# Moving the high-part rounding of some expert hidden units from ScalarE to GpSimd in the MoE tail loop

A Trainium2 kernel in raw Bass, reviewed for correctness before it was run.

## The reference

~~~python
import numpy as np
import jax
import jax.numpy as jnp
def _softmax(x, axis=-1):
    return jax.nn.softmax(x, axis=axis)
def _gelu(x):
    return jax.nn.gelu(x, approximate=True)
def _silu(x):
    return jax.nn.silu(x)
def _sigmoid(x):
    return jax.nn.sigmoid(x)
def _layernorm(x, axis=-1, eps=1e-05):
    m = jnp.mean(x, axis=axis, keepdims=True)
    v = jnp.var(x, axis=axis, keepdims=True)
    return (x - m) / jnp.sqrt(v + eps)
def _scatter_add(tgt, idx, src, axis=0):
    return tgt.at[idx].add(src)
def _segment_sum(src, seg, n):
    return jax.ops.segment_sum(src, seg, n)
kernel_name = 'mk_lm_tower_d1_tok_ids256_r4_a0cb89'
def setup_inputs(seed: int=0):
    np.random.seed(seed)
    _w = jnp.asarray
    def _rec_inputs():
        import jax
        import jax.numpy as jnp
        _rk = jax.random.key(seed)
        x = jax.random.randint(jax.random.fold_in(_rk, 1), (8, 512), 0, 64, jnp.int32)
        return x
    x = _rec_inputs()
    def _L0_tok_setup():
        import jax, jax.numpy as jnp
        import numpy as np
        D_MODEL = 128
        N_LAYERS = 4
        VOCAB = 64
        SEQ = 512
        BATCH = 8
        EPS = 1e-05
        def _ln(x, g, b):
            mu = jnp.mean(x, axis=-1, keepdims=True)
            var = jnp.mean(jnp.square(x - mu), axis=-1, keepdims=True)
            return (x - mu) * jax.lax.rsqrt(var + EPS) * g + b
        def _fast_memory(x, mask, W_upd, b_upd, W_f, b_f, decay_param):
            decay = jax.nn.sigmoid(decay_param[0])
            u = jnp.einsum('bsd,de->bse', x, W_upd) + b_upd
            u_t = jnp.swapaxes(u, 0, 1)
            m_t = jnp.swapaxes(mask, 0, 1)[..., None]
            def step(mem, inp):
                u_i, msk = inp
                new = decay * mem + u_i
                mem = msk * new + (1.0 - msk) * mem
                return (mem, mem)
            mem0 = jnp.zeros((x.shape[0], x.shape[2]), x.dtype)
            _, mems = jax.lax.scan(step, mem0, (u_t, m_t))
            mems = jnp.swapaxes(mems, 0, 1)
            return jnp.einsum('bsd,de->bse', mems, W_f) + b_f
        key = jax.random.key(seed)
        ks = jax.random.split(key, 16)
        d, dff = (D_MODEL, 4 * D_MODEL)
        s = 0.02
        inp = {'tokens': jax.random.randint(ks[0], (BATCH, SEQ), 0, VOCAB, dtype=jnp.int64), 'emb': jax.random.normal(ks[1], (VOCAB, d), jnp.float32) * s, 'W_upd': jax.random.normal(ks[2], (d, d), jnp.float32) * s, 'b_upd': jnp.zeros((d,), jnp.float32), 'W_f': jax.random.normal(ks[3], (d, d), jnp.float32) * s, 'b_f': jnp.zeros((d,), jnp.float32), 'decay_param': jnp.zeros((1,), jnp.float32), 'norm_g': jnp.ones((d,), jnp.float32), 'norm_b': jnp.zeros((d,), jnp.float32), 'cms_ln_g': jnp.ones((N_LAYERS, d), jnp.float32), 'cms_ln_b': jnp.zeros((N_LAYERS, d), jnp.float32), 'cms_W1': jax.random.normal(ks[4], (N_LAYERS, d, dff), jnp.float32) * s, 'cms_b1': jnp.zeros((N_LAYERS, dff), jnp.float32), 'cms_W2': jax.random.normal(ks[5], (N_LAYERS, dff, d), jnp.float32) * s, 'cms_b2': jnp.zeros((N_LAYERS, d), jnp.float32), 'head_W': jax.random.normal(ks[6], (d, VOCAB), jnp.float32) * s, 'head_b': jnp.zeros((VOCAB,), jnp.float32)}
        return inp
    _L0_tok_all = _L0_tok_setup()
    _L0_tok_in = {k: v for k, v in _L0_tok_all.items() if k in ('emb', 'W_upd', 'b_upd', 'W_f', 'b_f', 'decay_param', 'norm_g', 'norm_b', 'cms_ln_g', 'cms_ln_b', 'cms_W1', 'cms_b1', 'cms_W2', 'cms_b2', 'head_W', 'head_b')}
    del _L0_tok_all
    def _L0_attn_setup():
        import jax, jax.numpy as jnp
        import numpy as np
        DIM = 64
        HEADS = 4
        DIM_HEAD = 32
        NUM_MEM = 4
        HIDDEN = HEADS * DIM_HEAD
        SCALE = DIM_HEAD ** (-0.5)
        def rmsnorm(x, g):
            n = jnp.linalg.norm(x, axis=-1, keepdims=True)
            return x / jnp.maximum(n, 1e-12) * g * x.shape[-1] ** 0.5
        key = jax.random.key(seed)
        ks = jax.random.split(key, 8)
        B, N = (4, 4096)
        return {'x': jax.random.normal(ks[0], (B, N, DIM), jnp.float32), 't': jax.random.normal(ks[1], (B,), jnp.float32), 'w_qkv': jax.random.normal(ks[2], (DIM, 3 * HIDDEN), jnp.float32) * 0.02, 'mem_kv': jax.random.normal(ks[3], (2, HEADS, DIM_HEAD, NUM_MEM), jnp.float32), 'w_out': jax.random.normal(ks[4], (HIDDEN, DIM), jnp.float32) * 0.02, 'b_out': jnp.zeros((DIM,), jnp.float32), 'g_out': jnp.ones((DIM,), jnp.float32), 'g_pre': jnp.ones((DIM,), jnp.float32)}
    _L0_attn_all = _L0_attn_setup()
    _L0_attn_in = {k: v for k, v in _L0_attn_all.items() if k in ('t', 'w_qkv', 'mem_kv', 'w_out', 'b_out', 'g_out', 'g_pre')}
    del _L0_attn_all
    def _L0_ffn_setup():
        import jax, jax.numpy as jnp
        import numpy as np
        E = 8
        K = 2
        D = 64
        H = 128
        DOUT = 64
        EPS = 1e-05
        key = jax.random.key(seed)
        ks = jax.random.split(key, 9)
        s = 0.02
        return {'x': jax.random.normal(ks[0], (4, 2048, D), jnp.float32), 'gamma': 1.0 + 0.05 * jax.random.normal(ks[1], (D,), jnp.float32), 'beta': 0.05 * jax.random.normal(ks[2], (D,), jnp.float32), 'Wr': 0.01 * jax.random.normal(ks[3], (D, E), jnp.float32), 'br': jnp.zeros((E,), jnp.float32), 'W1': s * jax.random.normal(ks[4], (E, D, H), jnp.float32), 'b1': s * jax.random.normal(ks[5], (E, H), jnp.float32), 'W2': s * jax.random.normal(ks[6], (E, H, DOUT), jnp.float32), 'b2': s * jax.random.normal(ks[7], (E, DOUT), jnp.float32)}
    _L0_ffn_all = _L0_ffn_setup()
    _L0_ffn_in = {k: v for k, v in _L0_ffn_all.items() if k in ('gamma', 'beta', 'Wr', 'br', 'W1', 'b1', 'W2', 'b2')}
    del _L0_ffn_all
    return {'x': x, 'L0_tok_emb': _L0_tok_in['emb'], 'L0_tok_W_upd': _L0_tok_in['W_upd'], 'L0_tok_b_upd': _L0_tok_in['b_upd'], 'L0_tok_W_f': _L0_tok_in['W_f'], 'L0_tok_b_f': _L0_tok_in['b_f'], 'L0_tok_decay_param': _L0_tok_in['decay_param'], 'L0_tok_norm_g': _L0_tok_in['norm_g'], 'L0_tok_norm_b': _L0_tok_in['norm_b'], 'L0_tok_cms_ln_g': _L0_tok_in['cms_ln_g'], 'L0_tok_cms_ln_b': _L0_tok_in['cms_ln_b'], 'L0_tok_cms_W1': _L0_tok_in['cms_W1'], 'L0_tok_cms_b1': _L0_tok_in['cms_b1'], 'L0_tok_cms_W2': _L0_tok_in['cms_W2'], 'L0_tok_cms_b2': _L0_tok_in['cms_b2'], 'L0_tok_head_W': _L0_tok_in['head_W'], 'L0_tok_head_b': _L0_tok_in['head_b'], 'L0_attn_t': _L0_attn_in['t'], 'L0_attn_w_qkv': _L0_attn_in['w_qkv'], 'L0_attn_mem_kv': _L0_attn_in['mem_kv'], 'L0_attn_w_out': _L0_attn_in['w_out'], 'L0_attn_b_out': _L0_attn_in['b_out'], 'L0_attn_g_out': _L0_attn_in['g_out'], 'L0_attn_g_pre': _L0_attn_in['g_pre'], 'L0_ffn_gamma': _L0_ffn_in['gamma'], 'L0_ffn_beta': _L0_ffn_in['beta'], 'L0_ffn_Wr': _L0_ffn_in['Wr'], 'L0_ffn_br': _L0_ffn_in['br'], 'L0_ffn_W1': _L0_ffn_in['W1'], 'L0_ffn_b1': _L0_ffn_in['b1'], 'L0_ffn_W2': _L0_ffn_in['W2'], 'L0_ffn_b2': _L0_ffn_in['b2']}
def reference(x, L0_tok_emb, L0_tok_W_upd, L0_tok_b_upd, L0_tok_W_f, L0_tok_b_f, L0_tok_decay_param, L0_tok_norm_g, L0_tok_norm_b, L0_tok_cms_ln_g, L0_tok_cms_ln_b, L0_tok_cms_W1, L0_tok_cms_b1, L0_tok_cms_W2, L0_tok_cms_b2, L0_tok_head_W, L0_tok_head_b, L0_attn_t, L0_attn_w_qkv, L0_attn_mem_kv, L0_attn_w_out, L0_attn_b_out, L0_attn_g_out, L0_attn_g_pre, L0_ffn_gamma, L0_ffn_beta, L0_ffn_Wr, L0_ffn_br, L0_ffn_W1, L0_ffn_b1, L0_ffn_W2, L0_ffn_b2):
    import jax
    import jax.numpy as jnp
    def _L0_tok_ref(tokens, emb, W_upd, b_upd, W_f, b_f, decay_param, norm_g, norm_b, cms_ln_g, cms_ln_b, cms_W1, cms_b1, cms_W2, cms_b2, head_W, head_b):
        import jax, jax.numpy as jnp
        import numpy as np
        D_MODEL = 128
        N_LAYERS = 4
        VOCAB = 64
        SEQ = 512
        BATCH = 8
        EPS = 1e-05
        def _ln(x, g, b):
            mu = jnp.mean(x, axis=-1, keepdims=True)
            var = jnp.mean(jnp.square(x - mu), axis=-1, keepdims=True)
            return (x - mu) * jax.lax.rsqrt(var + EPS) * g + b
        def _fast_memory(x, mask, W_upd, b_upd, W_f, b_f, decay_param):
            decay = jax.nn.sigmoid(decay_param[0])
            u = jnp.einsum('bsd,de->bse', x, W_upd) + b_upd
            u_t = jnp.swapaxes(u, 0, 1)
            m_t = jnp.swapaxes(mask, 0, 1)[..., None]
            def step(mem, inp):
                u_i, msk = inp
                new = decay * mem + u_i
                mem = msk * new + (1.0 - msk) * mem
                return (mem, mem)
            mem0 = jnp.zeros((x.shape[0], x.shape[2]), x.dtype)
            _, mems = jax.lax.scan(step, mem0, (u_t, m_t))
            mems = jnp.swapaxes(mems, 0, 1)
            return jnp.einsum('bsd,de->bse', mems, W_f) + b_f
        mask = (tokens != 0).astype(emb.dtype)
        x = emb[tokens]
        x = x + _fast_memory(x, mask, W_upd, b_upd, W_f, b_f, decay_param)
        x = _ln(x, norm_g, norm_b)
        for i in range(N_LAYERS):
            h = _ln(x, cms_ln_g[i], cms_ln_b[i])
            h = jax.nn.gelu(jnp.einsum('bsd,df->bsf', h, cms_W1[i]) + cms_b1[i], approximate=False)
            h = jnp.einsum('bsf,fd->bsd', h, cms_W2[i]) + cms_b2[i]
            x = x + h
        return jnp.einsum('bsd,dv->bsv', x, head_W) + head_b
    def _L0_attn_ref(x, t, w_qkv, mem_kv, w_out, b_out, g_out, g_pre):
        import jax, jax.numpy as jnp
        import numpy as np
        DIM = 64
        HEADS = 4
        DIM_HEAD = 32
        NUM_MEM = 4
        HIDDEN = HEADS * DIM_HEAD
        SCALE = DIM_HEAD ** (-0.5)
        def rmsnorm(x, g):
            n = jnp.linalg.norm(x, axis=-1, keepdims=True)
            return x / jnp.maximum(n, 1e-12) * g * x.shape[-1] ** 0.5
        b, n, c = x.shape
        xn = rmsnorm(x, g_pre)
        qkv = xn @ w_qkv
        q, k, v = jnp.split(qkv, 3, axis=-1)
        def to_heads(z):
            return z.reshape(b, n, HEADS, DIM_HEAD).transpose(0, 2, 3, 1)
        q, k, v = map(to_heads, (q, k, v))
        mk = jnp.broadcast_to(mem_kv[0], (b, HEADS, DIM_HEAD, NUM_MEM))
        mv = jnp.broadcast_to(mem_kv[1], (b, HEADS, DIM_HEAD, NUM_MEM))
        k = jnp.concatenate([mk, k], axis=-1)
        v = jnp.concatenate([mv, v], axis=-1)
        q = jax.nn.softmax(q, axis=-2) * SCALE
        k = jax.nn.softmax(k, axis=-1)
        context = jnp.einsum('bhdn,bhen->bhde', k, v)
        out = jnp.einsum('bhde,bhdn->bhen', context, q)
        out = out.transpose(0, 3, 1, 2).reshape(b, n, HIDDEN)
        out = rmsnorm(out @ w_out + b_out, g_out)
        return out + x
    def _L0_ffn_ref(x, gamma, beta, Wr, br, W1, b1, W2, b2):
        import jax, jax.numpy as jnp
        import numpy as np
        E = 8
        K = 2
        D = 64
        H = 128
        DOUT = 64
        EPS = 1e-05
        mu = jnp.mean(x, axis=-1, keepdims=True)
        var = jnp.mean(jnp.square(x - mu), axis=-1, keepdims=True)
        xn = (x - mu) * jax.lax.rsqrt(var + EPS) * gamma + beta
        logits = jnp.einsum('bsd,de->bse', xn, Wr) + br
        top_vals, top_idx = jax.lax.top_k(logits, K)
        w = jax.nn.softmax(top_vals, axis=-1)
        w_full = jnp.einsum('bsk,bske->bse', w, jax.nn.one_hot(top_idx, E, dtype=w.dtype))
        y = jnp.zeros(x.shape[:-1] + (DOUT,), x.dtype)
        for e in range(E):
            h = jax.nn.gelu(jnp.einsum('bsd,dh->bsh', xn, W1[e]) + b1[e], approximate=False)
            y_e = jnp.einsum('bsh,hd->bsd', h, W2[e]) + b2[e]
            y = y + y_e * w_full[..., e, None]
        return y
    h = _L0_tok_ref(x, L0_tok_emb, L0_tok_W_upd, L0_tok_b_upd, L0_tok_W_f, L0_tok_b_f, L0_tok_decay_param, L0_tok_norm_g, L0_tok_norm_b, L0_tok_cms_ln_g, L0_tok_cms_ln_b, L0_tok_cms_W1, L0_tok_cms_b1, L0_tok_cms_W2, L0_tok_cms_b2, L0_tok_head_W, L0_tok_head_b)
    h = h + _L0_attn_ref(_layernorm(h, axis=-1), L0_attn_t, L0_attn_w_qkv, L0_attn_mem_kv, L0_attn_w_out, L0_attn_b_out, L0_attn_g_out, L0_attn_g_pre)
    h = h + _L0_ffn_ref(_layernorm(h, axis=-1), L0_ffn_gamma, L0_ffn_beta, L0_ffn_Wr, L0_ffn_br, L0_ffn_W1, L0_ffn_b1, L0_ffn_W2, L0_ffn_b2)
    return h
_drawn_inputs = setup_inputs
def setup_inputs(seed=0):
    import zlib
    import numpy as np
    out = dict(_drawn_inputs(seed))
    spreads = {'L0_tok_b_upd': (0.0, 0.1),
     'L0_tok_b_f': (0.0, 0.1),
     'L0_tok_norm_g': (1.0, 0.2),
     'L0_tok_norm_b': (0.0, 0.1),
     'L0_tok_cms_ln_g': (1.0, 0.6),
     'L0_tok_cms_ln_b': (0.0, 0.8),
     'L0_tok_cms_b1': (0.0, 0.1),
     'L0_tok_cms_b2': (0.0, 0.1),
     'L0_tok_head_b': (0.0, 0.1),
     'L0_attn_b_out': (0.0, 0.1),
     'L0_attn_g_out': (1.0, 0.2),
     'L0_attn_g_pre': (1.0, 0.6),
     'L0_ffn_br': (0.0, 1.331)}
    factors = {'L0_tok_W_upd': 6.573,
     'L0_attn_mem_kv': 8.0,
     'L0_ffn_gamma': 8.0,
     'L0_ffn_beta': 8.0,
     'L0_ffn_Wr': 4.211,
     'L0_ffn_W1': 5.876,
     'L0_ffn_b1': 8.0,
     'L0_ffn_W2': 5.302,
     'L0_ffn_b2': 20.973}
    for name, (base, spread) in spreads.items():
        noise = np.random.default_rng([zlib.crc32(name.encode()), seed]).standard_normal(out[name].shape)
        drawn = base * np.exp(spread * noise) if base else spread * noise
        out[name] = jnp.asarray(drawn.astype(out[name].dtype))
    for name, factor in factors.items():
        out[name] = (out[name] * factor).astype(out[name].dtype)
    return out
~~~

## The kernel before

This version passed the check below.

Parts that the change does not touch are left out, as marked.

~~~python
import concourse.bass as bass
from concourse import mybir
from contextlib import ExitStack
fp32 = mybir.dt.float32
fp32r = mybir.dt.float32r
i32 = mybir.dt.int32
u32 = mybir.dt.uint32
ALU = mybir.AluOpType
ACT = mybir.ActivationFunctionType
AX = mybir.AxisListType
P = 128
B, S, V = 8, 512, 64
NT = S // P
D, L = 128, 4
F = 4 * D // P
D2 = 64
HEADS, DH, NMEM = 4, 32, 4
E = 8
EPS = 1e-5
FREE = 1
SKEW = 4
LEAD = 6
GATES_AT = (4, 8, 20, 26, 32, 46, 54)
REPEATS = 3
FILLERS = (3, 3, 0, 1, 2, 1, 0, 2)
AHEAD = 5
SPREAD_BY_PE = 3
HALF = B // 2
HEAD_BANK = (7, 6)
HIDDEN_BANK = (4, 0)
EARLY_HEADS = 5
FIRST_LAP = -B - 1
W1_BANK = (0, 5, 4, 5)
POOL_ROWS = (3, 4, 5, 7)
W2_ORDER = (3, 0, 1, 2)
TOKC = B
C_BUPD, C_BF, C_NG, C_NB = 0, 1, 2, 3
C_LNG, C_LNB, C_B2 = 4, 8, 12
C_B1 = 16
C_GPRE, C_GAMMA, C_BETA = 32, 33, 34
C_EB1 = 35
C_MK = 43
NCOL = 47
R_HEADB, R_BOUT, R_GOUT, R_BR, R_DECAY = 0, 64, 128, 192, 200
NROW = 201
K_ID, K_CEN, K_BLK, K_II, K_BACK8, K_VOC, K_SEL, K_HALF = 0, 128, 256, 384, 448, 456, 457, 465
NCON = 466
LO_BY_DVE = (0, 2, 4, 6)
UNITS = B * E
WHOLE = (E + 3, 2 * E + 3)
WHOLE_EXPERTS = (3,)
ALONE = (UNITS - 2, UNITS - 1)
def place_in(n):
    return n if n < 4 else 2 * n - 4
def place_ffn(j):
    return 2 * j + 5 if j < 3 else B + j
def q_bank(b):
    return 6 if b < 7 else 1
def product_bank(b):
    return 7 if b < 7 else 5
def ez_bank(b):
    return 6 if b < 4 else 1
def logits_bank(p):
    return 1 if p else 6
def gates_bank(b):
    return 1 if b else 2
GROUPS = ((0, 4), (4, 2), (6, 2))
GROUP_OF = (0, 0, 0, 0, 1, 1, 2, 2)
def spread_bank(n):
    return (2, 3)[n % 2] if n < 2 * E else (2, 3, 5)[(n - 2 * E + 2) % 3]
def last_use(n, bank_of):
    return max((k for k in range(n) if bank_of(k) == bank_of(n) and not alone(k)), default=None)
def whole(n):
    return n in WHOLE
def alone(n):
    return n in ALONE
def alone_before(n):
    return sum(alone(k) for k in range(n))
def gated(n):
    return sum(not alone(k) for k in range(n))
def split(n):
    return not whole(n) and not alone(n)
def rounded(n):
    return sum(split(k) for k in range(n))
def lo_by_dve(n):
    return split(n) and (n % E in LO_BY_DVE or n == UNITS - 3)
def ends_row(n):
    return all(alone(k) for k in range(n + 1, (n // E + 1) * E))
def units_by_dve(n):
    return sum(lo_by_dve(k) for k in range(n))
class Own:
    def __init__(self, engine, semaphore):
        self.engine, self.semaphore, self.n = engine, semaphore, 0
    def inc(self, instruction):
        instruction.then_inc(self.semaphore, 1)
        self.n += 1
        return self.n
    def wait(self, value):
        self.engine.wait_ge(self.semaphore, value)
def build(nc, tok_in, emb_in, wupd_in, wf_in, w1_in, w2_in, headw_in, cols_in, rows_in, cons_in,
          wqkv_in, wout_in, memv_in, wr_in, ew1_in, ew2_in, eb2_in, out_hbm):
    ctx = ExitStack()
    with ctx:
        def sb(name, shape, dt=fp32):
            return ctx.enter_context(nc.sbuf_tensor(name, shape, dt))
        def sem(name):
            return ctx.enter_context(nc.semaphore(name))
        x = sb("x", [P, B, S])
        w_all = sb("w_all", [P, L, 2, F, 2, P])
        hid = sb("hid", [P, 2, F, S])
        hid_hi = sb("hid_hi", [P, 2, F, S], fp32r)
        hid_lo = sb("hid_lo", [P, 2, F, S], fp32r)
        xn = sb("xn", [P, 2, S])
        xn_hi = sb("xn_hi", [P, 2, S], fp32r)
        xn_lo = sb("xn_lo", [P, 2, S], fp32r)
        hh = sb("hh", [P, 2, B, NT * D2])
        cols = sb("cols", [P, NCOL])
        rows = sb("rows", [P, NROW])
        cons = sb("cons", [P, NCON])
# ... lines 120 to 190 left out
        KEXP = S + NMEM
        roots_hbm = nc.dram_tensor("roots", (4, P * NT), fp32).ap()
# ... lines 193 to 210 left out
        R = B * NT
# ... lines 212 to 223 left out
        NHG, NSLOT = 8, 6
        hw_hi = weights_space[:, 5120:5120 + NSLOT * S].bitcast(fp32r)
        y_sb = scratch[:, 5:7, :]
        def hg(s):
            return hid[:, 0, s, :] if s < 4 else x[:, s - 2, :]
        def hw(s):
            return hid[:, 1, s, :] if s < 4 else x[:, s - 4, :]
        def hw_lo(s):
            if s < 4:
                return (xn_hi, xn_lo)[s // 2][:, s % 2, :]
            return weights_space[:, 4096 + (s - 4) * S:4096 + (s - 3) * S].bitcast(fp32r)
        ps = ctx.enter_context(nc.psum_tensor("ps", [P, 8, 512], fp32))
        bank = [ps[:, n, :] for n in range(8)]
        YB, TB, BB = 4, 6, 7
        def parts_of_row(b):
            return (slice(0, S),) if b < B - 1 else (slice(0, S // 2), slice(S // 2, S))
        def sum_bank(b, k):
            return bank[6 + b % 2] if b < B - 1 else bank[6 * k]
        ld = {n: sem("ld_" + n) for n in
              ("cons", "cols", "rows", "emb", "wupd", "wf", "w1", "w2", "headw", "wqkv", "wout",
# ... lines 244 to 260 left out
        onehot_dve, onehot_pool = sem("onehot_dve"), sem("onehot_pool")
        decay_done, looked_up = sem("decay_done"), sem("looked_up")
        decay_copied, scanned, pre_ready = sem("decay_copied"), sem("scanned"), sem("pre_ready")
        x_t, stats_ready, rstd_ready = sem("x_transposed"), sem("stats_ready"), sem("rstd_ready")
        rstd_stored, rstd_loaded = sem("rstd_stored"), sem("rstd_loaded")
        rstd_bc, normed, x_ready = sem("rstd_broadcast"), sem("normed"), sem("x_ready")
        x0_ready, memory_looked_up = sem("x0_ready"), sem("memory_looked_up")
        xhi_ready, xlo_ready = sem("xhi_ready"), sem("xlo_ready")
        mm1_done, gelu_done = sem("mm1_done"), sem("gelu_done")
        hhi_ready, hlo_ready, mm2_done = sem("hhi_ready"), sem("hlo_ready"), sem("mm2_done")
        head_done, h0_ready, mv0_ready = sem("head_done"), sem("h0_ready"), sem("mv0_ready")
        sr_ready, xc_ready = sem("sr_ready"), sem("xc_ready")
        z_ready, zhi_ready, zlo_ready = sem("z_ready"), sem("zhi_ready"), sem("zlo_ready")
        res_ready = sem("residual_ready")
        z_t, zt_ready = sem("z_transposed"), sem("zt_ready")
        k_done, qv_done = sem("k_done"), sem("qv_done")
        kmax_ready, kexp_ready, v_ready = sem("kmax_ready"), sem("kexp_ready"), sem("v_ready")
        qsub_ready, qexp_ready, qn_ready = sem("qsub_ready"), sem("qexp_ready"), sem("qn_ready")
        k_t, kt_ready, q_t, qt_ready = sem("k_t"), sem("kt_ready"), sem("q_t"), sem("qt_ready")
        ctx_done, ctm_ready, m_done, m_ready = (sem("ctx_done"), sem("ctm_ready"), sem("m_done"),
                                                sem("m_ready"))
        o_done, osq_ready, osum_ready, r2_ready = (sem("o_done"), sem("osq_ready"), sem("osum_ready"),
                                                   sem("r2_ready"))
        h1_ready, mv1_ready, s1_ready = sem("h1_ready"), sem("mv1_ready"), sem("s1_ready")
        ez_ready, ezhi_ready, ezlo_ready = sem("ez_ready"), sem("ezhi_ready"), sem("ezlo_ready")
        ez_t, ezt_ready, eza_ready = sem("ez_t"), sem("ezt_ready"), sem("eza_ready")
        logits_taken = sem("logits_taken")
        router_done, gap_ready, gate_tanh = sem("router_done"), sem("gap_ready"), sem("gate_tanh")
        gates_ready, gates_t, gates_copied = sem("gates_ready"), sem("gates_t"), sem("gates_copied")
        pad_zeroed = sem("pad_zeroed")
        e1_done, wb_done, eg_done = sem("e1_done"), sem("wb_done"), sem("eg_done")
        hw_ready, hwhi_act = sem("hw_ready"), sem("hwhi_act")
        alone_done, alone_taken = sem("alone_done"), sem("alone_taken")
        hwlo_dve, hwlo_pool = sem("hwlo_dve"), sem("hwlo_pool")
        e2_done, y_done, y_copied = sem("e2_done"), sem("y_done"), sem("y_copied")
        yt_done, out_ready = sem("yt_done"), sem("out_ready")
        stored = [sem("stored0"), sem("stored1")]
        def alone_out(n):
            half = (n - ALONE[0]) % 2 * (S // 2)
            return bank[1 if n >= E else 6][:, half:half + S // 2]
        def per_tile(ap, width):
            return ap.unsqueeze(2).broadcast_to([P, NT, width])
        def tiles(ap, width=D2):
            return ap.rearrange("p (t c) -> p t c", c=width)
        def row64(first):
            return rows[:, first:first + D2].unsqueeze(1).broadcast_to([P, NT, D2])
        def o_view(b):
            return bank[product_bank(b)].rearrange("p (w t c) -> p w t c", w=2, t=NT)
        qv_view = ps[:, 2:4, :].rearrange("p a n -> p (a n)").rearrange("p (t w c) -> p t w c", t=NT, w=2)
        block = ctx.enter_context(nc.Block())
        @block.sync
        def _(sp):
            def load(name, dst, src):
                sp.dma_start(dst, src).then_inc(ld[name], 16)
            def load_tokens(c):
                piece = slice(c * (B * S // TOKC), (c + 1) * (B * S // TOKC))
                sp.dma_start(toks[:, piece], tok_in[piece].partition_broadcast(P)).then_inc(ld_tok[c], 16)
            load("cons", cons[:, :], cons_in)
            load("emb", emb2, emb_in)
            load("wupd", wupd, wupd_in)
            load("cols", cols[:, :], cols_in)
            load("rows", rows[:, :], rows_in.partition_broadcast(P))
            load("wf", wf, wf_in)
            for c in range(3):
                load_tokens(c)
            load("w1", w1_raw.rearrange("p l n -> p (l n)"), w1_in)
            for c in range(3, 5):
                load_tokens(c)
            load("w2", w2_raw[:, :, :].rearrange("p l n -> p (l n)"), w2_in)
# ... lines 330 to 339 left out
            for j in range(SPREAD_BY_PE, L * B):
                slot = j % 4
                if j < SPREAD_BY_PE + L:
                    sp.wait_ge(w2_lo_ready, j - SPREAD_BY_PE + 1)
                sp.wait_ge(rstd_ready, B + j + 1)
                sp.dma_start(roots_hbm[slot].rearrange("(p t) -> p t", t=NT), rstd[:, slot, :]).then_inc(rstd_stored, 16)
                sp.wait_ge(rstd_stored, (j - SPREAD_BY_PE + 1) * 16)
                sp.wait_ge(normed, B + j - 3 + FREE)
                sp.dma_start(rstd_row[:, slot, :], roots_hbm[slot].partition_broadcast(P)).then_inc(rstd_loaded, 16)
            for b in range(B):
                dst = out_hbm[b, :, :].rearrange("(t p) c -> p t c", p=P)
# ... lines 351 to 357 left out
        def _(pool):
# ... lines 359 to 368 left out
            def inverse_root_of_input(n):
# ... lines 370 to 373 left out
                pool.tensor_tensor(rstd[:, place % 4, :], var_x[:, n, :], mhalf[:, 0:NT],
                                   ALU.pow).then_inc(rstd_ready, 1)
            def inverse_root_of_row(n, slot):
                pool.wait_ge(stats_ready, n + 1 + FREE)
                st, vi = stats6[:, slot, :, :], var_in[:, slot, :, :]
                own.inc(pool.tensor_tensor(vi[:, 0, :], st[:, :, 1], st[:, :, 4], ALU.subtract))
                v = own.inc(pool.tensor_tensor(vi[:, 1, :], st[:, :, 2], st[:, :, 5], ALU.add))
# ... lines 381 to 387 left out
                own.wait(v)
                pool.tensor_tensor(rstd[:, slot, :], vi[:, 0, :], two[:, 0:NT], ALU.mult).then_inc(rstd_ready, 1)
            def one_hot(n):
                pool.wait_ge(ld_tok[n], 16)
# ... lines 392 to 445 left out
                own.wait(v)
                pool.tensor_tensor(r2[:, k, :], e2o[:, k, :], mhalf[:, 0:NT], ALU.pow).then_inc(r2_ready, 1)
            def expert_norm(b, k):
                pool.wait_ge(mv1_ready, b + 1)
                mv, vi = mv1[:, k, :, :], h1v[:, k, :, :]
                v = own.inc(pool.tensor_scalar(vi[:, 0, :], mv[:, :, 1], 1.0 + EPS, EPS * EPS, ALU.mult, ALU.add))
                own.inc(pool.tensor_scalar(vi[:, 1, :], mv[:, :, 0], -1.0, None, ALU.mult))
                own.wait(v)
                v = own.inc(pool.tensor_tensor(s1[:, k, :], vi[:, 0, :], mhalf[:, 0:NT], ALU.pow))
                own.wait(v)
                pool.tensor_tensor(s1_shift[:, k, :], vi[:, 1, :], s1[:, k, :], ALU.mult).then_inc(s1_ready, 1)
            pool.wait_ge(ld["ew2"], 16)
            for k, e in enumerate(WHOLE_EXPERTS):
                pool.tensor_copy(w2_whole[:, k, 0:D2], ew2_raw[:, e, :]).then_inc(whole_ready, 1)
            pool.memset(w2_whole[:, :, D2:P], 0.0).then_inc(whole_ready, 1)
            for b in range(3):
                roots_of(b)
                centred(b)
                if b:
                    residual_base(b - 1)
            for m in range(FIRST_LAP, 0):
                a, e, f = m + 9, m + 6, m + 5
                if f >= 0:
                    expert_norm(f, f % 2)
                if a + 3 < B:
                    centred(a + 3)
                if e >= 0:
                    output_norm(e, e % 2)
                if a + 3 < B:
                    roots_of(a + 3)
                if a + 2 < B:
                    residual_base(a + 2)
            def hidden_lo(n):
                slot = n % NSLOT
                pool.wait_ge(hwhi_act, rounded(n + 1))
                pool.tensor_tensor(hw_lo(slot), hw(slot), hw_hi[:, slot * S:(slot + 1) * S].bitcast(fp32),
                                   ALU.subtract).then_inc(hwlo_pool, 1)
            for n in range(UNITS):
                if n == 3:
                    expert_norm(5, 1)
                if n == 7:
                    output_norm(6, 0)
                if n == E + 2:
                    output_norm(7, 1)
                if n == E + 3:
                    expert_norm(6, 0)
                if n == 2 * E + 1:
                    expert_norm(7, 1)
                if split(n) and not lo_by_dve(n):
                    hidden_lo(n)
        @block.scalar
        def _(act):
            act.preload_act_table(ACT.Gelu)
            act.wait_ge(ld["rows"], 16)
            act.activation(small[:, 0:1], rows[:, R_DECAY:R_DECAY + 1], ACT.Tanh, scale=0.5).then_inc(tanh_done, 1)
            def decays(n):
                act.wait_ge(decay_done, n + 1)
                if n >= 2:
                    act.wait_ge(scanned, n - 1 + FREE)
                act.activation(scratch[:, 2 + n % 2, :], bank[n % 2], ACT.Copy).then_inc(decay_copied, 1)
            def affine(n):
                act.wait_ge(normed, place_in(n) + 1 + FREE)
                act.activation(x[:, n, :], x[:, n, :], ACT.Identity, bias=cols[:, C_NB:C_NB + 1],
                               scale=cols[:, C_NG:C_NG + 1]).then_inc(x0_ready, 1)
            def sum_squares(n):
                act.wait_ge(x_t, place_in(n) + 1)
                for t in range(NT):
                    last = act.activation(squares[:, n % F, t * P:(t + 1) * P], bank[TB][:, t * P:(t + 1) * P],
                                          ACT.Square, accum_out=squares_sum[:, n, t:t + 1])
                last.then_inc(stats_ready, 1)
            def w1_in(l):
                act.activation(scratch[:, 4 + l, :], w1_raw[:, l, :], ACT.Copy,
                               scale=cols[:, C_LNG + l:C_LNG + l + 1]).then_inc(w1_scaled, 1)
            def w2_hi(i):
                l = W2_ORDER[i]
                act.activation(w_all[:, l, 1, :, 0, :].bitcast(fp32r),
                               w2_raw[:, l, :].rearrange("p (f n) -> p f n", f=F), ACT.Copy).then_inc(w2_hi_ready, 1)
            def w1_hi(l):
                act.wait_ge(w1_centred, l + 1)
                act.activation(w_all[:, l, 0, :, 0, :].bitcast(fp32r),
                               bank[W1_BANK[l]].rearrange("p (f n) -> p f n", f=F),
                               ACT.Copy).then_inc(w1_hi_ready, 1)
            act.wait_ge(ld["cols"], 16)
            decays(0)
            decays(1)
# ... lines 531 to 597 left out
            for j in range(L * B):
# ... lines 599 to 612 left out
                for f in range(F):
                    gelu_of(j, f)
                    if f % 2:
                        hidden_hi_of(j, f // 2)
                    if f == 1 and j < L * B - 1:
                        xhi(j + 1)
                    if f == 3 and j < 2:
                        affine(5 + j)
                    if f == 3 and j == 0:
                        w1_hi(2)
                    if f == 1 and j == 1:
                        w1_hi(3)
                    if f == 1 and j == L * B - 1:
                        z_hi(0, 0)
            def z_turned(b, k):
# ... lines 628 to 682 left out
            def gelu(n):
                act.wait_ge(e1_done, n + 1)
                if n >= NHG and alone(n - NHG):
                    act.wait_ge(alone_done, alone_before(n - NHG + 1))
                elif n >= NHG:
                    act.wait_ge(hw_ready, gated(n - NHG + 1))
                act.activation(hg(n % NHG), bank[HIDDEN_BANK[n % 2]], ACT.Gelu,
                               bias=eb1_fold[:, n % E:n % E + 1]).then_inc(eg_done, 1)
            def hidden_hi(n):
                slot = n % NSLOT
                act.wait_ge(hw_ready, gated(n + 1))
                act.activation(hw_hi[:, slot * S:(slot + 1) * S], hw(slot), ACT.Copy).then_inc(hwhi_act, 1)
            z_turned(0, 0)
            z_hi(1, 1)
            act.preload_act_table(ACT.Exp)
            z_turned(1, 1)
            for m in range(FIRST_LAP, -1):
# ... lines 700 to 705 left out
                    q_turned(d, d % 2)
                if f >= 0:
                    ez_of(f, f % 2)
                    ez_hi(f, f % 2)
                exp_k(a, a % 2)
                if a + 2 < B:
                    z_hi(a + 2, a % 2)
                if 0 < a and a + 1 < B:
                    z_turned(a + 1, (a + 1) % 2)
                copy_v(a, a % 2)
                if f >= 0:
                    expert_z_turned(f)
                exp_q(a, a % 2)
            output_squares(5, 1)
            act.preload_act_table(ACT.Gelu)
            gelu(0)
            k_turned(7, 1)
            q_turned(6, 0)
            gelu(1)
            gate(0)
            gelu(2)
            ez_of(4, 0)
            ez_hi(4, 0)
            gelu(3)
            copy_gates(0)
            gelu(4)
            expert_z_turned(4)
            gelu(5)
            for n in range(UNITS + SKEW + 2):
                m, u = divmod(n, E)
                if u == SKEW + 1 and n >= E:
                    copy_sum(m - 1)
                if n + LEAD < UNITS:
                    gelu(n + LEAD)
                if 1 <= n <= UNITS and split(n - 1):
                    hidden_hi(n - 1)
                if n == 2:
                    q_turned(7, 1)
                if n == 5:
                    output_squares(6, 0)
                if n in (7, 8):
                    ez_of(5, 1, pair(n - 7))
                if n == E + 1:
                    ez_hi(5, 1)
                    output_squares(7, 1)
                if n == E + 5:
                    expert_z_turned(5)
                if n in (2 * E - 1, 2 * E):
                    ez_of(6, 0, pair(n - (2 * E - 1)))
                if n == 2 * E + 1:
                    ez_hi(6, 0)
                if n in (2 * E + 6, 2 * E + 7):
                    ez_of(7, 1, pair(n - (2 * E + 6)))
                if n == 2 * E + 7:
                    expert_z_turned(6)
                if n == 3 * E:
                    ez_hi(7, 1)
                if n == 4 * E - 3:
                    expert_z_turned(7)
                if n == 2 * E + 4:
                    gate(1)
                if n == 5 * E:
                    gate(2)
                if n in GATES_AT:
                    copy_gates(GATES_AT.index(n) + 1)
        @block.vector
        def _(dve):
            own = Own(dve, own_dve)
            for free in (stats_ready, normed, scanned, out_ready):
# ... lines 775 to 807 left out
            dve.tensor_tensor(tab[V:P], tab_full[V:P], tab_hi[V:P].bitcast(fp32), ALU.subtract).then_inc(tables_ready, 1)
            def row_stats(slot, waited):
                dve.wait_ge(x_t, waited)
                for t in range(NT):
                    last = dve.bn_stats(stats6[:, slot, t, :], bank[TB][:, t * P:(t + 1) * P])
                last.then_inc(stats_ready, 1)
            def one_hot(n):
# ... lines 815 to 850 left out
            def norm_x(j):
                if j < SPREAD_BY_PE:
                    dve.wait_ge(rstd_bc, place_ffn(j) + 1)
                    dve.tensor_tensor(xn[:, j % 2, :], x[:, j % B, :], bank[BB], ALU.mult).then_inc(normed, 1)
                else:
                    dve.wait_ge(rstd_loaded, (j - SPREAD_BY_PE + 1) * 16)
                    dve.tensor_tensor(xn[:, j % 2, :], x[:, j % B, :], rstd_row[:, j % 4, :], ALU.mult).then_inc(normed, 1)
# ... lines 858 to 944 left out
            for j in range(L * B):
                if 0 < j and j + 3 < L * B:
                    row_stats((j + 3) % 4, j + (B + 4))
                if j + 1 < L * B:
# ... lines 949 to 1092 left out
                chain(dve.reduce_max(top[:, 3, r], e2, AX.X))
                own.inc(dve.tensor_tensor(o2, e2, each(top[:, 3, r], p), ALU.is_equal))
                return own.n
            def weights(p, v):
                r = group(p)
                o1, o2, total, gap, w = (a[:, r, :] for a in (oh1, oh2, eq1, eq2, wgt))
                own.wait(v)
                own.inc(dve.tensor_tensor(total, o1, o2, ALU.add))
                chain(dve.tensor_tensor(gap, o1, o2, ALU.subtract))
                dve.wait_ge(gate_tanh, p + 1)
                chain(dve.tensor_tensor(w, gap, each(top[:, 5, r], p), ALU.mult))
                own.inc(dve.tensor_tensor(w, w, total, ALU.add))
                return own.n
            def gates_out(p, v):
                r = group(p)
                for k, n in enumerate(ALONE[0::2]):
                    b, e = divmod(n, E)
                    if GROUP_OF[b] == p:
                        own.wait(v)
                        own.inc(dve.tensor_scalar(gate_half[:, k, :, :], wgt[:, b * NT:(b + 1) * NT, e:e + 2], 0.5, None, ALU.mult))
                twice = wgt[:, r, :].unsqueeze(2).broadcast_to([P, group_size(p), 2, E])
                parts = w_pad[:, r, 0:4 * E].rearrange("p r (c n) -> p r c n", c=2)
                own.wait(v)
                chain(dve.tensor_copy(parts[:, :, :, 0:E].bitcast(fp32r), twice))
                dve.tensor_tensor(parts[:, :, :, E:2 * E].bitcast(fp32r), twice, parts[:, :, :, 0:E],
                                  ALU.subtract).then_inc(gates_ready, 1)
            def dve_job(n):
                slot = n % NSLOT
                dve.wait_ge(eg_done, n + 1)
                dve.wait_ge(wb_done, gated(n + 1))
                dve.tensor_tensor(hw(slot), hg(n % NHG), bank[spread_bank(n)],
                                  ALU.mult).then_inc(hw_ready, 1)
            def hidden_lo(n):
                slot = n % NSLOT
                dve.wait_ge(hwhi_act, rounded(n + 1))
                dve.tensor_tensor(hw_lo(slot), hw(slot), hw_hi[:, slot * S:(slot + 1) * S].bitcast(fp32),
                                  ALU.subtract).then_inc(hwlo_dve, 1)
            def output(b):
                for k, part in enumerate(parts_of_row(b)):
                    t = slice(part.start // P, part.stop // P)
                    halves, row = tiles(sum_bank(b, k), P)[:, t, :], tiles(h1[:, b, :])[:, t, :]
                    dve.wait_ge(yt_done, b + k + 1)
                    v = own.inc(dve.tensor_tensor(row, halves[:, :, 0:D2], row, ALU.add))
                    own.wait(v)
                    dve.tensor_tensor(row, halves[:, :, D2:P], row, ALU.add).then_inc(out_ready, 1)
            def alone_sum(n):
                k = ALONE.index(n)
                dve.wait_ge(alone_done, k + 1)
                own.wait(own.n)
                for t in range(NT):
                    part = slice(t * D2, (t + 1) * D2)
                    v = own.inc(dve.scalar_tensor_tensor(h1[:, n // E, :][:, part], alone_out(n)[:, part],
                                                         gate_half[:, k // 2, t, k % 2:k % 2 + 1],
                                                         h1[:, n // E, :][:, part], ALU.mult, ALU.add))
                own.wait(v)
                dve.sem_inc(alone_taken, 1)
            v_total = [0] * B
            for m in range(FIRST_LAP, -1):
                a, c, e, f = m + 9, m + 8, m + 6, m + 5
                max_k(a, a % 2)
                negated(a % 2, own.n)
                if a == 0:
                    z_lo(1, 1)
                if e >= 0:
                    output_sums(e, e % 2)
                max_q(a, a % 2)
                sub_q(a, a % 2, own.n)
                if a == 0:
                    head_moments(4)
# ... lines 1162 to 1196 left out
            for n in range(UNITS + E + 1):
                m, u = divmod(n, E)
                if n < UNITS and not alone(n):
                    dve_job(n)
                if n == 1:
# ... lines 1202 to 1207 left out
                if n == E:
                    scaled_output(6, 0)
                if n == E + 1:
                    residual_moments(6, 0)
                if n == E + 2:
                    expert_z_lo(5, 1)
                    output_sums(7, 1)
                if n == E + 5:
                    scaled_output(7, 1)
                if n == E + 6:
                    residual_moments(7, 1)
                if n == 2 * E + 2:
                    expert_z_lo(6, 0)
                if n == 3 * E + 1:
                    expert_z_lo(7, 1)
                if n in (2 * E + 1, 4 * E + 3):
                    p = 1 if n < 3 * E else 2
                    take_logits(p)
                    v = first_max(p)
                if n in (2 * E + 2, 4 * E + 5):
                    v = first_hot(p, v)
                if n in (2 * E + 3, 4 * E + 6):
                    v = second_max(p, v)
                if n in (2 * E + 4, 4 * E + 7):
                    v = second_hot(p, v)
                if n in (2 * E + 5, 5 * E + 1):
                    v = weights(p, v)
                if n in (2 * E + 6, 5 * E + 2):
                    gates_out(p, v)
                if u == 0 and n == UNITS + E:
                    alone_sum(UNITS - 2)
                    alone_sum(UNITS - 1)
                if u == 0 and n >= 2 * E:
                    output(m - 2)
                if 1 <= n <= UNITS and lo_by_dve(n - 1):
                    hidden_lo(n - 1)
        @block.tensor
        def _(pe):
            def mm(out, lhsT, rhs, start=True, stop=True):
                return pe.matmul(out, lhsT, rhs, start=start, stop=stop)
            pe.wait_ge(ld["cons"], 16)
            pe.wait_ge(ld["emb"], 16)
            pe.transpose(bank[6][:, 0:P], emb2, ident).then_inc(embt_done, 1)
            pe.wait_ge(ld["wupd"], 16)
            pe.wait_ge(embt_copied, 1)
            mm(bank[7][:, 0:P], wupd, embT).then_inc(u_done, 1)
            pe.wait_ge(ld["wf"], 16)
            pe.wait_ge(ld["cols"], 16)
            pe.wait_ge(u_ready, 2)
            mm(bank[4][:, 0:1], centre, cols[:, C_BF:C_BF + 1])
            mm(bank[5][:, 0:P], uT, wf).then_inc(tmem_done, 1)
            def turn(src, ready, count, n, every_fourth=False):
                pe.wait_ge(ready, count)
                pe.wait_ge(stats_ready, n + FREE)
                fourths = src.rearrange("p (q t) -> p t q", t=NT)
                for t in range(NT):
                    part = fourths[:, t, :] if every_fourth else src[:, t * P:(t + 1) * P]
                    last = pe.transpose(bank[TB][:, t * P:(t + 1) * P], part, ident)
                last.then_inc(x_t, 1)
            def broadcast(slot, n):
                pe.wait_ge(rstd_ready, n + 1)
                pe.wait_ge(normed, n + FREE)
                for t in range(NT):
                    last = pe.transpose(bank[BB][:, t * P:(t + 1) * P], rstd[:, slot, t:t + 1].broadcast_to([P, P]), ident)
                last.then_inc(rstd_bc, 1)
            def look_up(n):
                row = onehot[:, n * S:(n + 1) * S]
                if n in POOL_ROWS:
                    pe.wait_ge(onehot_pool, POOL_ROWS.index(n) + 1)
                else:
                    pe.wait_ge(onehot_dve, sum(k not in POOL_ROWS for k in range(n + 1)))
                if n >= 2:
                    pe.wait_ge(decay_copied, n - 1)
# ... lines 1281 to 1391 left out
            for j in range(L * B):
                if 1 < j and j + 3 < B:
                    turn(x[:, j + 3, :], x0_ready, j + 4, place_ffn(j + 3), every_fourth=True)
                elif B <= j + 3 and j + 3 < L * B:
                    turn(x[:, (j + 3) % B, :], x_ready, j + (4 - B), place_ffn(j + 3), every_fourth=True)
                if j == 0:
# ... lines 1398 to 1401 left out
                    turn(x[:, 3, :], x0_ready, 4, place_ffn(3), every_fourth=True)
                else:
                    up(j)
                if j == 1:
# ... lines 1406 to 1590 left out
            def spread_gates(n):
# ... lines 1592 to 1594 left out
                last = last_use(n, spread_bank)
                if last is not None and n != 2 * E:
                    pe.wait_ge(hw_ready, gated(last + 1))
                mm(bank[spread_bank(n)], sel[:, e:e + 1].broadcast_to([P, P]), row_of(wT_all, n)).then_inc(wb_done, 1)
            def bias_sum(n):
# ... lines 1600 to 1603 left out
            def second_products(n):
                b, e, slot = n // E, n % E, n % NSLOT
                if whole(n):
                    pe.wait_ge(whole_ready, len(WHOLE_EXPERTS) + 1)
                    pe.wait_ge(hw_ready, gated(n + 1))
                    mm(bank[6 + b % 2], w2_whole[:, WHOLE_EXPERTS.index(e), :], hw(slot), start=False, stop=False)
                    return
                w = ew2[:, e, :, :].rearrange("p h n -> p (h n)")
                if lo_by_dve(n):
                    pe.wait_ge(hwlo_dve, units_by_dve(n + 1))
                else:
                    pe.wait_ge(hwlo_pool, rounded(n + 1) - units_by_dve(n + 1))
                mm(bank[6 + b % 2], w, hw_hi[:, slot * S:(slot + 1) * S], start=False, stop=False)
                last = mm(bank[6 + b % 2], w, hw_lo(slot), start=False, stop=ends_row(n))
                if ends_row(n):
                    last.then_inc(y_done, 1)
            def turn_sum(b):
                if b == B - 1:
                    pe.wait_ge(out_ready, b + FREE)
                for k, part in enumerate(parts_of_row(b)):
# ... lines 1624 to 1626 left out
                    last.then_inc(yt_done, 1)
            for n in range(UNITS + SKEW + 4):
                m, u = divmod(n, E)
                if n < UNITS:
                    if u == 0:
                        pe.wait_ge(gates_copied, m + 1)
                    if n == E + SKEW:
                        pe.wait_ge(h1_ready, 7)
                    if not alone(n):
                        spread_gates(n)
                if n + LEAD < UNITS:
                    hidden(n + LEAD)
                if u == SKEW and m < B:
                    bias_sum(m * E)
                if n == 0:
# ... lines 1642 to 1648 left out
                if n in GATES_AT:
                    turn_gates(GATES_AT.index(n) + 1)
                if SKEW <= n < UNITS + SKEW and not alone(n - SKEW):
                    second_products(n - SKEW)
                if n in (UNITS - 3, UNITS - 2):
                    alone_product(n + 1)
                if u == SKEW + 3 and n >= E:
                    turn_sum(m - 1)
                if n == E + 5:
# ... lines 1658 to 1666 left out
def kernel(**inputs):
# ... lines 1668 to 1714 left out
    args = [nc.dram_tensor("in_" + n, t.shape, mybir.dt.from_np(t.dtype), kind="ExternalInput").ap()
            for n, t in arrays.items()]
    out = nc.dram_tensor("out", (B, S, D2), fp32, kind="ExternalOutput").ap()
# ... lines 1718 to 1721 left out
~~~

## The change

In the expert phase, each split unit's gated hidden row is rounded to fp32r as a high part, and the remainder becomes a low part, so that two fp32r matmuls carry the precision. The change takes one unit in eight, from the third batch row on, off ScalarE and lets GpSimd do its high-part copy, signalled on a new semaphore `hwhi_pool`. ScalarE's count becomes `rounded_by_act`. VectorE takes the low part of those units one iteration later, so that the GpSimd copy has time to finish.

~~~diff
--- before.py
+++ after.py
@@ -45,8 +45,9 @@
 NROW = 201
 K_ID, K_CEN, K_BLK, K_II, K_BACK8, K_VOC, K_SEL, K_HALF = 0, 128, 256, 384, 448, 456, 457, 465
 NCON = 466
 LO_BY_DVE = (0, 2, 4, 6)
+HI_BY_POOL = 2
 UNITS = B * E
 WHOLE = (E + 3, 2 * E + 3)
 WHOLE_EXPERTS = (3,)
 ALONE = (UNITS - 2, UNITS - 1)
@@ -81,8 +82,12 @@
 def split(n):
     return not whole(n) and not alone(n)
 def rounded(n):
     return sum(split(k) for k in range(n))
+def hi_by_pool(n):
+    return split(n) and n % E == HI_BY_POOL and n >= 2 * E
+def rounded_by_act(n):
+    return sum(split(k) and not hi_by_pool(k) for k in range(n))
 def lo_by_dve(n):
     return split(n) and (n % E in LO_BY_DVE or n == UNITS - 3)
 def ends_row(n):
     return all(alone(k) for k in range(n + 1, (n // E + 1) * E))
@@ -291,8 +296,9 @@
         e1_done, wb_done, eg_done = sem("e1_done"), sem("wb_done"), sem("eg_done")
         hw_ready, hwhi_act = sem("hw_ready"), sem("hwhi_act")
         alone_done, alone_taken = sem("alone_done"), sem("alone_taken")
         hwlo_dve, hwlo_pool = sem("hwlo_dve"), sem("hwlo_pool")
+        hwhi_pool = sem("hwhi_pool")
         e2_done, y_done, y_copied = sem("e2_done"), sem("y_done"), sem("y_copied")
         yt_done, out_ready = sem("yt_done"), sem("out_ready")
         stored = [sem("stored0"), sem("stored1")]
         def alone_out(n):
@@ -476,11 +482,15 @@
                 if a + 2 < B:
                     residual_base(a + 2)
             def hidden_lo(n):
                 slot = n % NSLOT
-                pool.wait_ge(hwhi_act, rounded(n + 1))
+                pool.wait_ge(hwhi_act, rounded_by_act(n + 1))
                 pool.tensor_tensor(hw_lo(slot), hw(slot), hw_hi[:, slot * S:(slot + 1) * S].bitcast(fp32),
                                    ALU.subtract).then_inc(hwlo_pool, 1)
+            def hidden_hi(n):
+                slot = n % NSLOT
+                pool.wait_ge(hw_ready, gated(n + 1))
+                pool.tensor_copy(hw_hi[:, slot * S:(slot + 1) * S], hw(slot)).then_inc(hwhi_pool, 1)
             for n in range(UNITS):
                 if n == 3:
                     expert_norm(5, 1)
                 if n == 7:
@@ -492,8 +502,10 @@
                 if n == 2 * E + 1:
                     expert_norm(7, 1)
                 if split(n) and not lo_by_dve(n):
                     hidden_lo(n)
+                if hi_by_pool(n):
+                    hidden_hi(n)
         @block.scalar
         def _(act):
             act.preload_act_table(ACT.Gelu)
             act.wait_ge(ld["rows"], 16)
@@ -736,9 +748,9 @@
                 if u == SKEW + 1 and n >= E:
                     copy_sum(m - 1)
                 if n + LEAD < UNITS:
                     gelu(n + LEAD)
-                if 1 <= n <= UNITS and split(n - 1):
+                if 1 <= n <= UNITS and split(n - 1) and not hi_by_pool(n - 1):
                     hidden_hi(n - 1)
                 if n == 2:
                     q_turned(7, 1)
                 if n == 5:
@@ -1123,9 +1135,12 @@
                 dve.tensor_tensor(hw(slot), hg(n % NHG), bank[spread_bank(n)],
                                   ALU.mult).then_inc(hw_ready, 1)
             def hidden_lo(n):
                 slot = n % NSLOT
-                dve.wait_ge(hwhi_act, rounded(n + 1))
+                if hi_by_pool(n):
+                    dve.wait_ge(hwhi_pool, sum(hi_by_pool(k) for k in range(n + 1)))
+                else:
+                    dve.wait_ge(hwhi_act, rounded_by_act(n + 1))
                 dve.tensor_tensor(hw_lo(slot), hw(slot), hw_hi[:, slot * S:(slot + 1) * S].bitcast(fp32),
                                   ALU.subtract).then_inc(hwlo_dve, 1)
             def output(b):
                 for k, part in enumerate(parts_of_row(b)):
@@ -1238,10 +1253,12 @@
                     alone_sum(UNITS - 2)
                     alone_sum(UNITS - 1)
                 if u == 0 and n >= 2 * E:
                     output(m - 2)
-                if 1 <= n <= UNITS and lo_by_dve(n - 1):
+                if 1 <= n <= UNITS and lo_by_dve(n - 1) and not hi_by_pool(n - 1):
                     hidden_lo(n - 1)
+                if 2 <= n and hi_by_pool(n - 2):
+                    hidden_lo(n - 2)
         @block.tensor
         def _(pe):
             def mm(out, lhsT, rhs, start=True, stop=True):
                 return pe.matmul(out, lhsT, rhs, start=start, stop=stop)
~~~

## The check

The check is the build for the chip, then a run in the instruction-level simulator with its race detector on. The run must end, and the outputs must be finite and agree with the reference within bounds. The ways it can end:

A. it passes
B. a data race: two accesses to the same memory (SBUF, PSUM or DRAM) that nothing orders, a PSUM bank conflict among them
C. a semaphore race: a wait that different increments can meet, or an increment or clear that is not ordered with a wait and can change what the wait sees
D. deadlock or hang: instructions wait on each other for ever, whether the build finds the cycle, the simulator stops, or the run times out
E. NaN or inf turns up in an output or on the way
F. wrong values: finite, but they differ from the reference by more than the check allows
G. a read of memory that was never written or still holds another tile's data, or an access out of bounds
H. the build refuses the kernel: no space, an operand or instruction that the hardware rules do not allow, or a check of the builder such as low-precision accumulation
I. the chip stops the program with an error

## The review, before the run

**Which units move.** `hi_by_pool(n)` needs `split(n)`, `n % E == 2` and `n >= 16`. Inside `range(UNITS)` that gives 18, 26, 34, 42, 50 and 58, six units. None is whole (11, 19) or alone (62, 63). All are `lo_by_dve`, since 2 is in `LO_BY_DVE`.

**`hw_hi` slot reuse, safe.** GpSimd writes slot `n % 6` after `pool.wait_ge(hw_ready, gated(n + 1))`.
- `dve_job(n)` raised that semaphore after `wb_done`. PE issues `spread_gates(n)` after `second_products(n - 5)`, so the readers of unit n-6 are finished.
- In the other direction, ScalarE's write for unit n+6 follows `second_products(n)`. That waited on `hwlo_dve`, which followed the `hwhi_pool` wait.

**`hw(slot)` and `hw_lo`, safe.** The GpSimd read of `hw` ends before the low part is taken, hence before PE uses the slot and before `dve_job(n + 6)` overwrites it. VectorE's own read after write on `hw` is closed through `hw_ready` and then `hwhi_pool`.

**ScalarE counts, safe.** ScalarE skips the moved units with `not hi_by_pool(n - 1)`. Both waits on `hwhi_act` now use `rounded_by_act(n + 1)`. The units that GpSimd lowers have n % 8 in {1, 3, 5, 7}, so their high parts always come from ScalarE.

**`hwlo_dve` order, safe for real units.** PE waits on `units_by_dve(n + 1)`, so low parts must be issued in unit order. Residue 0 is issued at trip residue 1, residue 2 now at 4, residue 4 at 5, and residue 6 at 7. The order holds.

**Mid-loop cycles, none found.** Unit 18's low part is issued after `dve_job(20)`. That job needs PE only through `second_products(15)`, while PE wants unit 18 at trip 22. GpSimd's earlier work, `hidden_lo(17)` and `expert_norm(7,1)`, does not depend on unit 18.

**Operands.** GpSimd already writes fp32r views in `hidden_lo`, and both operands of the new copy are SBUF. The copy does the same rounding as the ScalarE `Copy`.

**The end of the VectorE loop deserves the least trust.** The loop is `for n in range(UNITS + E + 1)`, so n runs from 0 to 72. The ordinary low-part line is bounded by `1 <= n <= UNITS`. The new line is only `if 2 <= n and hi_by_pool(n - 2):`, with no upper bound.

The predicates do not bound n either. `split(n)` is just "not whole and not alone", so it is true for indices past 63.
- At n = 68 the argument is 66. 66 is neither whole nor alone, 66 % 8 = 2 and 66 >= 16, so `hi_by_pool(66)` is true.
- VectorE therefore emits `hidden_lo(66)`. It waits on `hwhi_pool` for `sum(hi_by_pool(k) for k in range(67))`, which counts 18, 26, 34, 42, 50, 58 and 66, or 7.
- GpSimd issues `hidden_hi` only inside `for n in range(UNITS)`, so `hwhi_pool` stops at 6. Nothing else increments it.

VectorE's queue is in order, so it stops there for good. `alone_sum(62)`, `alone_sum(63)` and `output(7)` are all issued at n = 72, behind that wait. The final `out_ready` increments never come, so the last batch row cannot be completed or stored. Rows 0 to 6 are past their `output` calls by n = 64.

No data race precedes the stall, since every slot handoff above is ordered. The phantom subtraction itself, on slot 0, never executes.

A: 3%, B: 2%, C: 1%, D: 91%, E: 0.5%, F: 1%, G: 0.5%, H: 1%, I: 0%

Forecast: D

## The result

The version deadlocked.

~~~text
DeadlockException: Deadlock detected!
simulate(): machine quiescent with 6 timeline(s) still parked — deadlock:
  core 0 I-240: parked on SemWait { wait: SyncWait { sync_type: semaphore, id: 234, ant_name: Some("out_ready"), wait_mode: sem_ge_imm, wait_value: Some(9), wait_reg: None }, receive_overhead_ns: 0 }
  core 0 I-3582: parked on SemWait { wait: SyncWait { sync_type: semaphore, id: 229, ant_name: Some("hwhi_pool"), wait_mode: sem_ge_imm, wait_value: Some(7), wait_reg: None }, receive_overhead_ns: 7 }
  core 0 I-3584: parked on DeviceAcquire { device: Engine { engine: DVE, component: WAIT_STAGE }, role: OTHER, parts: DeviceParts { mask: 65535, mode: 0 } }
  core 0 I-6307: parked on SemWait { wait: SyncWait { sync_type: semaphore, id: 97, ant_name: Some("barrier_Pool_Activation_PE_DVE_SP_release"), wait_mode: sem_ge_imm, wait_value: Some(1), wait_reg: None }, receive_overhead_ns: 4 }
  core 0 I-6309: parked on SemWait { wait: SyncWait { sync_type: semaphore, id: 97, ant_name: Some("barrier_Pool_Activation_PE_DVE_SP_release"), wait_mode: sem_ge_imm, wait_value: Some(1), wait_reg: None }, receive_overhead_ns: 12 }
  core 0 I-6315: parked on SemWait { wait: SyncWait { sync_type: semaphore, id: 96, ant_name: Some("barrier_Pool_Activation_PE_DVE_SP_gather"), wait_mode: sem_ge_imm, wait_value: Some(4), wait_reg: None }, receive_overhead_ns: 8 }
  Core 0: DVE is stuck at I-3582 (TensorTensor, kernel.py:1143): hwhi_pool (Sem229) is 6 and must be >= 7. Everything found on this core that adds to it has run; PL I-946 (TensorCopy, kernel.py:492) is the last in program order.
  Core 0: PL is stuck at I-6315 (EventSemaphore, just after kernel.py:487): barrier_Pool_Activation_PE_DVE_SP_gather (Sem96) is 2 and must be >= 4. DVE I-6310 (Drain, just after kernel.py:1152) would add 1, but comes 18 instructions after I-3582, where DVE is stuck; 1 more instruction would add to it.
  Core 0: SP is stuck at I-240 (DMACopy, kernel.py:360): out_ready (Sem234) is 8 and must be >= 9. DVE I-3602 (TensorTensor, kernel.py:1152) would add 1, but comes 14 instructions after I-3582, where DVE is stuck; 1 more instruction would add to it.
  Core 0: PE is stuck at I-6309 (EventSemaphore, just after kernel.py:1643): barrier_Pool_Activation_PE_DVE_SP_release (Sem97) is 0 and must be >= 1. PL I-6316 (EventSemaphore) would add 4, but comes 1 instruction after I-6315, where PL is stuck.
[cut]
~~~

## The repair

A later version passed the same check. Against the failing version:

~~~diff
--- before.py
+++ after.py
@@ -1250,19 +1250,19 @@
                 if n in (2 * E + 6, 5 * E + 2):
                     gates_out(p, v)
                 if u == 0 and n == UNITS + E:
                     alone_sum(UNITS - 2)
                     alone_sum(UNITS - 1)
                 if u == 0 and n >= 2 * E:
                     output(m - 2)
                 if 1 <= n <= UNITS and lo_by_dve(n - 1) and not hi_by_pool(n - 1):
                     hidden_lo(n - 1)
-                if 2 <= n and hi_by_pool(n - 2):
+                if 2 <= n < UNITS + 2 and hi_by_pool(n - 2):
                     hidden_lo(n - 2)
         @block.tensor
         def _(pe):
             def mm(out, lhsT, rhs, start=True, stop=True):
                 return pe.matmul(out, lhsT, rhs, start=start, stop=stop)
             pe.wait_ge(ld["cons"], 16)
             pe.wait_ge(ld["emb"], 16)
             pe.transpose(bank[6][:, 0:P], emb2, ident).then_inc(embt_done, 1)
             pe.wait_ge(ld["wupd"], 16)
~~~

## Why

**The fault.** The new line in the VectorE loop has no upper bound:

`if 2 <= n and hi_by_pool(n - 2):`

The loop is `for n in range(UNITS + E + 1)`, so n runs from 0 to 72, while real units are 0 to 63. The line above it is closed by `1 <= n <= UNITS`.

The predicate does not bound its argument either. `hi_by_pool(n)` is `split(n) and n % E == HI_BY_POOL and n >= 2 * E`, and `split(n)` means only "not whole and not alone". Index 66 is neither, its residue is 2, and it is at least 16. At trip 68 VectorE therefore emits `hidden_lo(66)` for a unit that does not exist.

**The arithmetic.** `hidden_lo(66)` waits for `sum(hi_by_pool(k) for k in range(n + 1))`, which counts 18, 26, 34, 42, 50, 58 and 66, making 7. No other trip yields 7, because the trips after 60 and up to 72 pass 59 to 70, and only 66 qualifies.

GpSimd increments `hwhi_pool` only in `hidden_hi`, inside `for n in range(UNITS)`. That gives 18 to 58, six increments. The tool reports the same: "hwhi_pool (Sem229) is 6 and must be >= 7. Everything found on this core that adds to it has run".

**Waiter and holder in code order.** GpSimd's loop comes first in the text. Its last `hidden_hi` is for unit 58, and that has run (kernel.py:492). VectorE's wait comes later, at trip 68, on the subtraction of `hidden_lo` (kernel.py:1143). No instruction holds the missing increment, so this is not a cycle: VectorE waits for a seventh increment that was never written.

**The other parked engines follow from it.**
- After trip 68, VectorE still has `alone_sum(UNITS - 2)`, `alone_sum(UNITS - 1)` and `output(7)` to issue, all at n = 72.
- `out_ready` stands at 8: one free count, plus one for each of rows 0 to 6. SP waits for 9, the first half of row 7, which kernel.py:1152 would add.
- GpSimd has reached the closing barrier, where 2 of 4 arrivals are in. VectorE's drain is one of those missing.
- PE waits for the barrier's release, which GpSimd gives only after the gather.

**The repair.** One line changes, to `if 2 <= n < UNITS + 2 and hi_by_pool(n - 2):`. The argument now stays at or below 63, and the last moved unit, 58, is still served at trip 60. The phantom instruction and its wait disappear, so this is a cure. The lower bound does no work here, since `hi_by_pool` already asks for 16 or more. The repaired version passed, and it keeps the predicates, the semaphore, the GpSimd copy, the ScalarE skip and the one-trip delay unchanged, so none of them had to change; the predicate's missing bound did harm only together with the open guard.

Adding `n < UNITS` to `hi_by_pool` should also remove the phantom unit (not run). Lowering the wait to 6 would not be a cure: the subtraction would run on slot 0 for no unit and add a stray count to `hwlo_dve` (not run).

**Not settled.** The report does not name the trip of I-3582; it follows from the value 7. The owner of I-6307 and the second missing barrier arrival are not named in the printed part. Nothing shown says whether the move saves time.

## On a chip

A chip would be expected to hang too, because the seventh increment is absent from the program and VectorE's queue is strict FIFO, so its output work for the last row could never start. This rests on the code and on the Trainium skill's "Debugging Trainium Hangs", which lists unsatisfiable semaphore waits among the causes of kernel hangs; no chip run is shown.

## The review in hindsight

The review was right. The deciding step was to compare the new guard with the loop's real range, 0 to 72, and then to ask whether the predicate itself stops at 63: "`split(n)` is just "not whole and not alone", so it is true for indices past 63." It then counted both sides, 7 waited for and 6 raised. It also foresaw that rows 0 to 6 would be through and row 7 would not, which `out_ready` at 8 confirms.

One small flaw is real. "The copy does the same rounding as the ScalarE `Copy`" was stated without a line or page behind it. The failing run never got as far as a comparison of outputs. On the rounding, the repaired version's pass shows no more than that the results with the GpSimd copy stay within bounds.

## What to carry to other kernels

When work in a software-pipelined loop is delayed by another trip, recheck both ends of its guard against the loop's full range, the drain trips included. A predicate built from remainders and exclusions can hold for indices past the last unit, so either the guard or the predicate must carry the bound. For each new semaphore, list the indices that raise it and the indices counted in the largest wait; here six against seven showed the hang before any run.
